# A change to a kernel

A Trainium2 kernel in raw Bass. Each change is traced through the code before it is run; then its result is given, and at the end why.

## The inputs

From the reference program:

~~~python
kernel_name = 'mk_gnn_resnorm_d4_gnn_r64_f253d2'
~~~

The reference program's inputs, by name, type and shape:

~~~text
x: float32 [100000, 32]
src: int32 [25000]
dst: int32 [25000]
edge_attr_3: float32 [25000, 3]
edge_weight: float32 [25000]
L1_gnn_attn_w: float32 [64]
L2_gnn_w1: float32 [1, 64]
L2_gnn_b1: float32 [64]
L2_gnn_w2: float32 [64, 384]
L2_gnn_b2: float32 [384]
L3_gnn_W1: float32 [32, 64]
L3_gnn_b1: float32 [64]
L3_gnn_W2: float32 [64, 32]
L3_gnn_b2: float32 [32]
~~~

## The kernel

This version passes the check below. Parts that the changes do not touch are left out, as marked.

~~~python
from contextlib import ExitStack
from math import factorial, pi, sqrt
import numpy as np
import concourse.bass as bass
from concourse import mybir
F32 = mybir.dt.float32
BF16 = mybir.dt.bfloat16
I32 = mybir.dt.int32
U32 = mybir.dt.uint32
ALU = mybir.AluOpType
ACT = mybir.ActivationFunctionType
AX = mybir.AxisListType
P = 128
D = 32
HID = 64
U = 14
EPS = 1e-5
BIG = 1e30
PARTS = 4
APPNP_STEPS = 10
RW = D + 2
NB = 32
NQ = P // D
C7 = 7
MULT = 8
K1 = 72
K2 = 24
SLOT_BITS = 15
def sizes(n_nodes, n_edges):
    t = -(-n_edges // (P * 2 * U)) * 2 * U
    chunk = P * NB
    return t, P * t, -(-n_nodes // chunk) * chunk
def _cg(j1, j2, j3, m1, m2, m3):
    if m1 + m2 != m3:
        return 0.0
    f = factorial
    pre = sqrt((2 * j3 + 1) * f(j3 + j1 - j2) * f(j3 - j1 + j2) * f(j1 + j2 - j3) / f(j1 + j2 + j3 + 1))
    pre *= sqrt(f(j3 + m3) * f(j3 - m3) * f(j1 - m1) * f(j1 + m1) * f(j2 - m2) * f(j2 + m2))
    s = 0.0
    for k in range(max(0, j2 - j3 - m1, j1 - j3 + m2), min(j1 + j2 - j3, j1 - m1, j2 + m2) + 1):
        s += (-1) ** k / (f(k) * f(j1 + j2 - j3 - k) * f(j1 - m1 - k) * f(j2 + m2 - k)
                          * f(j3 - j2 + m1 + k) * f(j3 - j1 - m2 + k))
    return pre * s
def _real_basis(l):
    a = np.zeros((2 * l + 1, 2 * l + 1), dtype=complex)
    a[l, l] = 1.0
    for m in range(1, l + 1):
        a[l + m, l + m] = (-1) ** m / sqrt(2)
        a[l + m, l - m] = 1.0 / sqrt(2)
        a[l - m, l - m] = 1j / sqrt(2)
        a[l - m, l + m] = -1j * (-1) ** m / sqrt(2)
    return a
def wigner_3j(l1, l2, l3):
    w = np.zeros((2 * l1 + 1, 2 * l2 + 1, 2 * l3 + 1), dtype=complex)
    for m1 in range(-l1, l1 + 1):
        for m2 in range(-l2, l2 + 1):
            if abs(m1 + m2) <= l3:
                w[m1 + l1, m2 + l2, l3 - m1 - m2] = ((-1) ** (l1 - l2 + m1 + m2) / sqrt(2 * l3 + 1)
                                                    * _cg(l1, l2, l3, m1, m2, m1 + m2))
    r = np.einsum("abc,ma,nb,oc->mno", w, _real_basis(l1).conj(), _real_basis(l2).conj(), _real_basis(l3).conj())
    top = r.flat[int(np.argmax(np.abs(r)))]
    return np.real(r / (top / abs(top)))
def gnn_kernel(nc, x, src, dst, dst_next, dst_first, rel, wt_cols, attn_w, w1, b1, w2, b2,
               gcn_w1, gcn_b1, gcn_w2, gcn_b2, ident, upper, out, n_edges):
    E = src.shape[0]
    T = E // P
    NR = out.shape[0] - E
    ROUNDS = NR // (P * NB)
    assert ROUNDS % 2 == 1 and ROUNDS >= 5
    GROUPS = T // U
    NK = NR // P // 8
    R_DIM = w2.shape[1]
# ... lines 73 to 79 left out
    rec = nc.dram_tensor("node_records", (NR + E, RW), F32).ap()
    rec_pairs = rec.rearrange("n (a b) -> (n a) b", b=2)
    feeders = nc.dram_tensor("feeders", (E, 1), F32).ap()
    edge_records = nc.dram_tensor("edge_records", (E, 4), F32).ap()
    short_slots = nc.dram_tensor("short_slots", (NR + E2, 1), F32).ap()
    short_table = nc.dram_tensor("short_table", (E2, D), F32).ap()
    messages = nc.dram_tensor("messages", (E + E2, D), F32).ap()
    tables = [nc.dram_tensor(f"edge_table_{i}", (E, D), F32).ap() for i in range(5)]
    with ExitStack() as ctx:
        def sb(name, shape, dt=F32):
            return ctx.enter_context(nc.sbuf_tensor(name, shape, dt))
        def sem(name):
            return ctx.enter_context(nc.semaphore(name))
        ps = ctx.enter_context(nc.psum_tensor("ps", [P, 8, 512], F32))
        carry = ps[:, 7, :]
        xd = sb("xd", [P, T, D])
        xs = sb("xs", [P, T, D])
        bufA = sb("bufA", [P, T * D])
        bufB = sb("bufB", [P, T * D])
        bufN = sb("bufN", [P, T * D])
        bufG = sb("bufG", [P, T * RW])
        contf = sb("contf", [P, D, T], BF16)
        A_jd = bufA[:].rearrange("p (j d) -> p j d", d=D)
        A_dj = bufA[:].rearrange("p (d j) -> p d j", d=D)
        B_dj = bufB[:].rearrange("p (d j) -> p d j", d=D)
        N_jd = bufN[:].rearrange("p (j d) -> p j d", d=D)
        N_dj = bufN[:].rearrange("p (d j) -> p d j", d=D)
        G_jd = bufG[:, 0:T * D].rearrange("p (j d) -> p j d", d=D)
# ... lines 108 to 128 left out
        dinv_s = sb("dinv_s", [P, T])
        dinv_d = sb("dinv_d", [P, T])
        relv = sb("relv", [P, T, 3])
        ta = sb("ta", [P, T])
        tb = sb("tb", [P, T])
        per_edge4 = sb("per_edge4", [P, 4 * T])
        erec = per_edge4[:].rearrange("p (j r) -> p j r", r=4)
        both = per_edge4[:, 0:2 * T].rearrange("p (r j) -> p r j", r=2)
        tc = per_edge4[:, 2 * T:3 * T]
        td = per_edge4[:, 3 * T:4 * T]
        lnv = sb("lnv", [P, T])
        lnw = sb("lnw", [P, T])
        first2 = sb("first2", [P, 2])
        init2 = sb("init2", [P, 2])
        colmax = sb("colmax", [P, 1])
        diag = sb("diag", [P, P])
        epsc = sb("epsc", [P, 1])
        zeroc = sb("zeroc", [P, 1])
        cand_key = sb("cand_key", [P, K1])
# ... lines 148 to 162 left out
        SW = K2 * D
# ... lines 164 to 166 left out
        id_sb = sb("id_sb", [P, P])
# ... lines 168 to 173 left out
        attn_sb = sb("attn_sb", [P, 2, D])
# ... lines 175 to 177 left out
        gw1_sb = sb("gw1_sb", [P, NQ * HID])
        gw2_sb = sb("gw2_sb", [P, 2, P])
        gb1_sb = sb("gb1_sb", [P, 1])
# ... lines 181 to 188 left out
        DW = NB * D
# ... lines 190 to 202 left out
        copied = [sem(f"copied{i}") for i in range(2)]
# ... lines 204 to 208 left out
        table_ready = sem("table_ready")
        table_stored = sem("table_stored")
        state_ready = sem("state_ready")
        vdone = sem("vdone")
# ... lines 213 to 237 left out
        scaled = sem("scaled")
# ... lines 239 to 246 left out
        dve_tick = sem("dve_tick")
# ... lines 248 to 252 left out
             "d_sq4", "d_var4", "d_rstd4", "d_done", "d_vdone", "d_ln", "d_ln4", "d_st", "d_back"))
        m_t = sem("m_t")
        m_in = sem("m_in")
        m_x = sem("m_x")
        m_h = sem("m_h")
        m_a = sem("m_a")
        m_b = sem("m_b")
        m_o = sem("m_o")
        m_y = sem("m_y")
        conv_open = sem("conv_open")
        wrow_in = [sem(f"wrow_in{i}") for i in range(2)]
        hid_ready = sem("hid_ready")
        hid_free = sem("hid_free")
# ... lines 266 to 268 left out
        LOADS = 15
        def part(c, width=1):
            n = -(-GROUPS // PARTS) * U
            return slice(c * n * width, min((c + 1) * n, T) * width)
        def dense_rounds(engine, step):
            for i in range(2):
                step(i, i, i == 0)
            with engine.Fori(1, ROUNDS // 2) as g:
                for u in range(2):
                    step(2 * g + u, u, False)
        def dense_stored(engine):
            for u in range(2):
                engine.wait_ge(d_out[u], 16 * ((ROUNDS + 1 - u) // 2))
        block = ctx.enter_context(nc.Block())
        @block.sync
        def _(sp):
# ... lines 285 to 306 left out
                def stage(c, h):
                    sp.dma_start(ring_idx[:, h, :], idx[:, bass.ds(c, U)]).then_inc(staged[h], 16)
                def take(g, h):
                    sp.wait_ge(landed[h], 16 * U * (first + g + 1))
                    sp.dma_start(dest[:, bass.ds((2 * g + h) * U * width, U * width)],
                                 ring_rows[:, h, 0:U * width]).then_inc(copied[h], 16)
                    sp.wait_ge(copied[h], 16 * (first + g + 1))
                    sp.sem_inc(sp_tick, 1)
# ... lines 315 to 324 left out
                def stage(c, h):
                    sp.dma_start(ring_idx[:, h, :], idx[:, bass.ds(c, U)]).then_inc(out_staged[h], 16)
                    sp.dma_start(ring_rows[:, h, 0:U * width],
                                 rows[:, bass.ds(c * width, U * width)]).then_inc(out_staged[h], 16)
# ... lines 329 to 337 left out
            H = GROUPS // 2
# ... lines 339 to 395 left out
        def _(pool):
            nc.gpsimd.iota(slot_i[:], pattern=[[1, T]], base=0, channel_multiplier=T).then_inc(iota_done, 1)
            nc.gpsimd.iota(e_slot_i[:], pattern=[[1, K2]], base=0, channel_multiplier=K2).then_inc(iota_done, 1)
            H = GROUPS // 2
            def gather(first, table, width, staged=staged, landed=landed):
                with pool.Fori(0, H) as g:
                    for h in range(2):
                        pool.wait_ge(staged[h], 16 * (first + g + 1))
                        pool.sem_inc(pool_tick, 1)
                        for c in range(U):
                            pool.indirect_dma_start(
                                ring_rows[:, h, c * width:(c + 1) * width], None, table,
                                bass.IndirectOffsetOnAxis(ap=ring_idx[:, h, c:c + 1], axis=0),
                            ).then_inc(landed[h], 16)
            def scatter(first, table, width):
                with pool.Fori(0, H) as g:
                    for h in range(2):
                        pool.wait_ge(out_staged[h], 32 * (first + g + 1))
                        pool.sem_inc(pool_tick, 1)
                        for c in range(U):
                            pool.indirect_dma_start(
                                table, bass.IndirectOffsetOnAxis(ap=ring_idx[:, h, c:c + 1], axis=0),
                                ring_rows[:, h, c * width:(c + 1) * width], None,
                            ).then_inc(scattered[h], 16)
# ... lines 420 to 422 left out
            def fetch(dest, table, idx, cols, landed):
                for c in range(cols):
                    pool.indirect_dma_start(dest(c), None, table,
                                            bass.IndirectOffsetOnAxis(ap=idx[:, c:c + 1], axis=0)).then_inc(landed, 16)
            def put(table, rows, idx, done):
                for c in range(K2):
                    pool.indirect_dma_start(table, bass.IndirectOffsetOnAxis(ap=idx[:, c:c + 1], axis=0),
                                            rows(c), None).then_inc(done, 16)
# ... lines 431 to 462 left out
        def _(pe):
# ... lines 464 to 500 left out
            def hand_on(width, lhs=link_f, tail=None):
                pe.wait_ge(tail_ready, n[0] + 1)
                mm(carry[:, 0:width], lhs[:], tail, start=True, stop=True).then_inc(carry_ready, 1)
                n[0] += 1
# ... lines 505 to 512 left out
            with pe.If(path < K2 + 1):
# ... lines 514 to 518 left out
                pe.wait_ge(s_tail, APPNP_STEPS)
                mm(carry[:, 0:D], link_f[:], tails, start=True, stop=True).then_inc(s_carry, 1)
            with pe.Else():
                with pe.Fori(0, APPNP_STEPS - 1) as it:
                    pe.wait_ge(g_tail, it + 1)
                    mm(carry[:, 0:D], link_f[:], tails, start=True, stop=True).then_inc(g_carry, 1)
            pe.wait_ge(tail_ready, n[0] + 1)
            mm(carry[:, 0:P], ones[:, 0:P], diag[:], start=True, stop=True).then_inc(carry_ready, 1)
            n[0] += 1
            hand_on(2, link_b, first2[:])
            hand_on(1, tail=ta[:, T - 1:T])
            hand_on(D, tail=tails)
            with pe.Fori(0, T // C7 // 2) as i:
                for s in range(2):
                    k = 2 * i + s
                    pe.wait_ge(hid_ready, k + 1)
                    for c in range(C7):
                        before = c - 5 + C7 if c >= 5 else c + 5 if c < 2 else c
                        pe.wait_ge(r_used, k * C7 + before + 1)
                        mm(ps[:, c % 5, 0:R_DIM], hid[s][:, c * P:(c + 1) * P], w2_sb[:],
                           start=True, stop=True).then_inc(r_ready, 1)
                    pe.wait_ge(r_ready, (k + 1) * C7)
                    pe.sem_inc(hid_free, 1)
            hand_on(D, tail=tails)
            hand_on(D, tail=tails)
            for m in range(2):
                with pe.Fori(0, T // 28) as i:
                    k = i + m * (T // 28)
                    pe.wait_ge(m_in, k + 1)
                    pe.wait_ge(m_x, k + 1)
                    for c in range(7):
                        ins = nc.tensor.transpose(ps[:, 0:2, :].rearrange("p a b -> p (a b)")[:, c * P:(c + 1) * P],
                                                  bufB[:, (21 + c) * P:(22 + c) * P], id_sb[:])
                    ins.then_inc(m_t, 1)
                    pe.wait_ge(m_a, k * 2 + 1)
                    xt = bufB[:, 0:7 * P]
                    for s in range(2):
                        for half in range(2):
                            o = half * 448
                            ins = mm(ps[:, 2 + 2 * s + half, 0:448], gw1_sb[:, s * P:(s + 1) * P],
                                     xt[:, o:o + 448], start=True, stop=True)
                    ins.then_inc(m_h, 1)
                    pe.wait_ge(m_a, k * 2 + 2)
                    pe.wait_ge(m_b, k + 1)
                    for c in range(7):
                        for s in range(2):
                            hs = bufB[:, (1 + s) * 7 * P + c * P:(1 + s) * 7 * P + (c + 1) * P]
                            ins = mm(ps[:, c // 4, (c % 4) * P + s * HID:(c % 4) * P + (s + 1) * HID], hs,
                                     gw2_sb[:, s, s * HID:(s + 1) * HID], start=True, stop=True)
                    ins.then_inc(m_o, 1)
            hand_on(D, tail=tails)
        @block.scalar
        def _(act_e):
            A = nc.scalar.activation
            nc.scalar.preload_act_table_set("natural_log_exp_and_others")
            x_rec = x[0:NR, :].rearrange("(k p n) d -> k p n d", k=8, p=P)
# ... lines 575 to 593 left out
            def dense_square(j, u):
                act_e.wait_ge(d_cent, j + 1)
                A(dsq, dy[u], ACT.Square).then_inc(d_sq, 1)
                act_e.dma_start(dx[u], chunk(x_c, j + 2)).then_inc(d_in[u], 16)
            def dense_rstd(n, k, var, ln, rstd, scale, eps):
                act_e.wait_ge(var, n + 1)
                A(stats[:, k, :], stats[:, k, :], ACT.Ln, bias=eps[:, 0:1], scale=scale).then_inc(ln, 1)
                act_e.wait_ge(ln, n + 1)
                A(stats[:, k, :], stats[:, k, :], ACT.Exp, bias=zeroc[:, 0:1], scale=-0.5).then_inc(rstd, 1)
            three = (1 + EPS + EPS * EPS) / D
            def dense_act(i, u, first, more=True):
# ... lines 605 to 613 left out
                act_e.wait_ge(d_hid, i + 1)
                A(dh0, flat2(ps[:, 2:4, :]), ACT.Relu, bias=gb1_sb[:, 0:1]).then_inc(d_relu_a, 1)
                act_e.wait_ge(d_sum, i + 1)
                A(dst_t, flat2(ps[:, 6:8, :]), ACT.Identity, bias=gb2c_col[:, 0:1]).then_inc(d_st, 1)
                act_e.wait_ge(d_back, i + 1)
                A(dsq4, flat2(ps[:, 6:8, :]), ACT.Square).then_inc(d_sq4, 1)
                dense_rstd(i, 2, d_var4, d_ln4, d_rstd4, 1.0 / D, epsc)
            dense_square(0, 0)
# ... lines 622 to 629 left out
            def ln_exp(t):
                A(t, t, ACT.Ln, bias=zeroc[:, 0:1]).then_inc(adone, 1)
                k_in[0] += 1
                act_e.wait_ge(adone, k_in[0])
                return A(t, t, ACT.Exp, bias=zeroc[:, 0:1], scale=-0.5)
            norms = [0]
            def layer_norm(y, tmp):
                n = PARTS * norms[0]
                norms[0] += 1
                def square(c):
                    act_e.wait_ge(centered, n + c + 1)
                    A(tmp[:, part(c, D)], y[:, part(c, D)], ACT.Square).then_inc(squared, 1)
                def rstd(c):
                    v = lnw[:, part(c)]
                    act_e.wait_ge(var_ready, n + c + 1)
                    A(v, v, ACT.Ln, bias=epsc[:, 0:1], scale=1.0 / D).then_inc(adone, 1)
                    k_in[0] += 1
                    act_e.wait_ge(adone, k_in[0])
                    A(v, v, ACT.Exp, bias=zeroc[:, 0:1], scale=-0.5).then_inc(rstd_ready, 1)
                square(0)
                for c in range(1, PARTS):
                    square(c)
                    rstd(c - 1)
                rstd(PARTS - 1)
            act_e.wait_ge(act_in, 1)
            for t in (norm_d, dinv_d, scale_s, dinv_s):
                ins = ln_exp(t[:])
            ins.then_inc(act_out, 1)
            flat = lambda t: t.rearrange("p j d -> p (j d)")
            layer_norm(flat(xd[:]), bufA[:])
            layer_norm(flat(xs[:]), bufA[:])
            act_e.wait_ge(act_in, 2)
            A(tb[:], tb[:], ACT.Exp, bias=zeroc[:, 0:1]).then_inc(act_out, 1)
            layer_norm(flat(xd[:]), bufA[:])
            wt_rows = wt_cols.rearrange("(k c) p -> k (c p)", c=C7)
# ... lines 665 to 668 left out
            for s in range(2):
                act_e.dma_start(wrow[s], wt_rows[s].partition_broadcast(HID)).then_inc(wrow_in[s], 16)
            with act_e.Fori(0, T // C7 // 2) as i:
                for s in range(2):
                    act_e.wait_ge(wrow_in[s], 16 * (i + 1))
                    act_e.wait_ge(hid_free, 2 * i + s + 1)
                    A(hid[s][0:HID, :], wrow[s], ACT.Relu, bias=b1_sb[:, 0:1], scale=w1_sb[:, 0:1]).then_inc(hid_ready, 1)
                    act_e.wait_ge(hid_ready, 2 * i + s + 1)
                    act_e.dma_start(wrow[s], wt_rows[bass.ds(2 * i + s + 2, 1)].rearrange("a c -> (a c)")
                                    .partition_broadcast(HID)).then_inc(wrow_in[s], 16)
            for s in range(2):
                act_e.wait_ge(wrow_in[s], 16 * (T // C7 // 2 + 1))
            layer_norm(flat(xd[:]), bufA[:])
            layer_norm(flat(xs[:]), bufA[:])
            for m, inp in enumerate((bufA[:], flat(xs[:]))):
                if m == 0:
                    act_e.wait_ge(m_x, 1)
                with act_e.Fori(0, T // 28) as i:
                    k = i + m * (T // 28)
                    A(bufB[:, 21 * P:28 * P], inp[:, bass.ds(i * 7 * P, 7 * P)], ACT.Copy).then_inc(m_in, 1)
                    act_e.wait_ge(m_t, k + 1)
                    A(bufB[:, 0:7 * P], ps[:, 0:2, :].rearrange("p a b -> p (a b)")[:, 0:7 * P], ACT.Copy).then_inc(m_a, 1)
                    act_e.wait_ge(m_h, k + 1)
                    A(bufB[:, 7 * P:14 * P].rearrange("p (a b) -> p a b", a=2), ps[:, 2:4, 0:448], ACT.Relu,
                      bias=gb1_sb[:, 0:1]).then_inc(m_a, 1)
            layer_norm(flat(xd[:]), bufA[:])
        @block.vector
        def _(dve):
            V = nc.vector
            done = [0]
            def link(ins):
                done[0] += 1
                ins.then_inc(vdone, 1)
                dve.wait_ge(vdone, done[0])
            def bj(col):
                return col.unsqueeze(2).to_broadcast([P, T, D])
            def bd(col):
                return col.unsqueeze(1).to_broadcast([P, D, T])
            turned = lambda t: t.rearrange("p j d -> p d j")
            flat = lambda t: t.rearrange("p j d -> p (j d)")
            V.memset(gw1_sb[:], 0.0).then_inc(vdone, 1)
            V.memset(gw2_sb[:], 0.0).then_inc(vdone, 1)
            V.memset(ones[:], 1.0).then_inc(vdone, 1)
            V.memset(epsc[:], EPS).then_inc(vdone, 1)
            V.memset(eps3c[:], EPS ** 3 / 1.21).then_inc(vdone, 1)
            V.memset(zeroc[:], 0.0).then_inc(vdone, 1)
            V.memset(cont[:, 0:1], 0.0).then_inc(vdone, 1)
            V.memset(rec_sb[0][:, :, D:RW], 0.0).then_inc(vdone, 1)
            V.memset(rec_sb[1][:, :, D:RW], 0.0).then_inc(vdone, 1)
            done[0] = 9
            dve.wait_ge(vdone, 9)
            dve.sem_inc(consts_ready, 1)
            V.memset(xs[:], 0.0).then_inc(zeros_ready, 1)
# ... lines 722 to 764 left out
            def dense_center(j, u):
                dve.wait_ge(d_in[u], 16 * (j // 2 + 1) if isinstance(j, int) else 8 * (j - u) + 16)
                V.tensor_reduce(stats[:, 0, :], by_node(dx[u]), AX.X, ALU.add).then_inc(d_vdone, 1)
                dve.wait_ge(d_vdone, 2 * j + 1)
                V.tensor_scalar(stats[:, 0, :], stats[:, 0, :], 1.0 / D, None, ALU.mult).then_inc(d_vdone, 1)
                dve.wait_ge(d_vdone, 2 * j + 2)
                V.tensor_tensor(by_node(dy[u]), by_node(dx[u]), over(0), ALU.subtract).then_inc(d_cent, 1)
            def dense_variance(j):
                dve.wait_ge(d_sq, j + 1)
                V.tensor_reduce(stats[:, 1, :], by_node(dsq), AX.X, ALU.add).then_inc(d_var, 1)
            def dense_scale(j, u):
                dve.wait_ge(d_rstd, j + 1)
                V.tensor_tensor(by_node(dy[u]), by_node(dy[u]), over(1), ALU.mult).then_inc(d_y, 1)
# ... lines 778 to 801 left out
            def add_carries(last_step):
                for d in range(D):
                    step = V.scalar_tensor_tensor(out=A_jd[:, :, d], in0=infirst[:], scalar=carry[:, d:d + 1],
                                                  in1=B_dj[:, d, :], op0=ALU.mult, op1=ALU.add)
                    if d < D - 1:
                        step.then_inc(carries_added, 1)
                last_step(step)
                added[0] += D - 1
                dve.wait_ge(carries_added, added[0])
            added = [0]
            def segment_sums():
                V.tensor_tensor_scan(bufB[:], contf[:].rearrange("p d j -> p (d j)"), bufA[:], 0.0,
                                     ALU.mult, ALU.add).then_inc(tail_ready, 1)
                n_carry[0] += 1
                dve.wait_ge(carry_ready, n_carry[0])
                add_carries(link)
            norms = [0]
            def layer_norm(y, tmp, signal=None, before=None):
                n = PARTS * norms[0]
                norms[0] += 1
                def center(c):
                    cols = part(c)
                    if before is not None:
                        before(c)
                    yc = y[:, cols]
                    w = cols.stop - cols.start
                    link(V.tensor_reduce(lnv[:, cols], yc, AX.X, ALU.add))
                    link(V.tensor_scalar(lnv[:, cols], lnv[:, cols], 1.0 / D, None, ALU.mult))
                    V.tensor_tensor(yc, yc, lnv[:, cols].unsqueeze(2).to_broadcast([P, w, D]), ALU.subtract).then_inc(centered, 1)
                def variance(c):
                    cols = part(c)
                    dve.wait_ge(squared, n + c + 1)
                    V.tensor_reduce(lnw[:, cols], tmp[:, cols], AX.X, ALU.add).then_inc(var_ready, 1)
                def scale(c):
                    cols = part(c)
                    yc = y[:, cols]
                    dve.wait_ge(rstd_ready, n + c + 1)
                    ins = V.tensor_tensor(yc, yc, lnw[:, cols].unsqueeze(2).to_broadcast(
                        [P, cols.stop - cols.start, D]), ALU.mult)
                    ins.then_inc(scaled, 1)
                    if signal is not None:
                        dve.wait_ge(scaled, n + c + 1)
                        dve.sem_inc(signal, 1)
                center(0)
                for c in range(1, PARTS):
                    center(c)
                    variance(c - 1)
                    if c > 1:
                        scale(c - 2)
                variance(PARTS - 1)
                scale(PARTS - 2)
                scale(PARTS - 1)
                dve.wait_ge(scaled, n + PARTS)
            def gathered(n):
                for h in range(2):
                    dve.wait_ge(copied[h], 16 * (GROUPS // 2) * (n + 1))
            def from_table():
                mask = act[:].bitcast(U32).unsqueeze(2).to_broadcast([P, T, D])
                link(V.copy_predicated(xs[:], mask, G_jd))
            gathered(1)
            link(V.tensor_scalar(act[:], G_rec[:, :, D + 1], 0.0, None, ALU.is_gt))
            link(V.tensor_tensor(ta[:], G_rec[:, :, D], slotdeg[:, :, 0], ALU.subtract))
            link(V.tensor_tensor(ta[:], ta[:], act[:], ALU.mult))
            link(V.tensor_tensor(ta[:], ta[:], slotdeg[:, :, 0], ALU.add))
            link(V.tensor_copy(src_slot_i[:], ta[:]))
# ... lines 867 to 875 left out
            link(V.tensor_tensor(tb[:], tb[:], act[:], ALU.mult))
            V.tensor_tensor_scan(ta[:], cont[:], act[:], 0.0, ALU.mult, ALU.add).then_inc(tail_ready, 1)
            dve.wait_ge(carry_ready, 3)
            link(V.scalar_tensor_tensor(out=lnv[:], in0=infirst[:], scalar=carry[:, 0:1], in1=ta[:],
                                        op0=ALU.mult, op1=ALU.add))
            dve.sem_inc(feeders_ready, 1)
            def greatest(dest, keys, count):
                for k in range(0, count, 8):
                    link(V.max(dest[:, k:k + 8], keys))
                    if k + 8 < count:
                        link(V.match_replace(keys, dest[:, k:k + 8], keys, 0.0))
# ... lines 887 to 924 left out
                def note(ins):
                    s_done[0] += 1
                    ins.then_inc(s_vdone, 1)
                    dve.wait_ge(s_vdone, s_done[0])
                def sd(col):
                    return col.unsqueeze(1).to_broadcast([P, D, K2])
                def sj(col):
                    return col.unsqueeze(2).to_broadcast([P, K2, D])
# ... lines 933 to 980 left out
                def s_sums(mark, carry_count):
                    V.tensor_tensor_scan(scan2, cont2, msg2, 0.0, ALU.mult, ALU.add).then_inc(s_tail, 1)
                    dve.wait_ge(s_carry, carry_count)
                    mark(V.tensor_tensor(short_dj(tmp2), sd(e_infirst[:]),
                                         carry[:, 0:D].unsqueeze(2).to_broadcast([P, D, K2]), ALU.mult))
                    mark(V.tensor_tensor(short_jd(sum2).rearrange("p j d -> p d j"), short_dj(scan2),
                                         short_dj(tmp2), ALU.add))
                    dve.sem_inc(s_table_ready, 1)
# ... lines 989 to 1001 left out
                    def mark(ins):
                        marks[0] += 1
                        ins.then_inc(s_vdone, 1)
                        dve.wait_ge(s_vdone, s_base + it * s_per + marks[0])
# ... lines 1006 to 1023 left out
            with dve.Else():
                g_per, H = 4, GROUPS // 2
                dve.sem_inc(g_table_ready, 1)
                with dve.Fori(0, APPNP_STEPS - 1) as it:
                    def mark(k):
                        dve.wait_ge(g_vdone, it * g_per + k)
                    for h in range(2):
                        dve.wait_ge(g_copied[h], it * 16 * H + 16 * H)
                    V.tensor_tensor(A_dj, turned(G_jd), bd(scale_s[:]), ALU.mult).then_inc(g_vdone, 1)
                    mark(1)
                    V.scalar_tensor_tensor(out=bufA[:], in0=bufN[:], scalar=0.1, in1=bufA[:],
# ... lines 1035 to 1041 left out
                    mark(3)
                    V.tensor_tensor(A_jd.rearrange("p j d -> p d j"), B_dj, G_dj, ALU.add).then_inc(g_vdone, 1)
                    mark(4)
                    dve.sem_inc(g_table_ready, 1)
            link(V.tensor_scalar(ta[:], norm_d[:], 0.9, None, ALU.mult))
            link(V.tensor_tensor(A_jd, A_jd, bj(ta[:]), ALU.mult))
            link(V.scalar_tensor_tensor(out=flat(xd[:]), in0=flat(xd[:]), scalar=1.1, in1=bufA[:],
                                        op0=ALU.mult, op1=ALU.add))
            layer_norm(xd[:], A_jd, parts_ready)
            def leaf(t):
                link(V.tensor_scalar(flat(t), flat(t), 1.1, None, ALU.mult))
            def carried():
                n_carry[0] += 1
                dve.wait_ge(carry_ready, n_carry[0])
            leaf(xs[:])
            layer_norm(xs[:], A_jd)
            link(V.tensor_tensor(A_jd, xd[:], attn_sb[:, 1, :].unsqueeze(1).to_broadcast([P, T, D]), ALU.mult))
            link(V.tensor_reduce(td[:], A_jd, AX.X, ALU.add))
            gathered(2)
            from_table()
            link(V.tensor_tensor(A_jd, xs[:], attn_sb[:, 0, :].unsqueeze(1).to_broadcast([P, T, D]), ALU.mult))
            link(V.tensor_reduce(tb[:], A_jd, AX.X, ALU.add))
            link(V.tensor_scalar(ta[:], cont[:], -1.0, BIG, ALU.add, ALU.mult))
            link(V.tensor_tensor_scan(tc[:], ta[:], tb[:], -BIG, ALU.add, ALU.max))
            V.tensor_scalar(diag[:], id_sb[:], tc[:, T - 1:T], None, ALU.mult).then_inc(tail_ready, 1)
            carried()
            link(V.tensor_tensor(diag[:], link_b[:], carry[:, 0:P], ALU.mult))
            link(V.tensor_tensor(diag[:], diag[:], nolink[:], ALU.add))
# ... lines 1070 to 1084 left out
            for t in (tb, tc):
                link(V.tensor_tensor(t[:], t[:], td[:], ALU.add))
                link(V.scalar_tensor_tensor(out=t[:], in0=t[:], scalar=0.01, in1=t[:], op0=ALU.mult, op1=ALU.max))
            V.tensor_tensor(tb[:], tb[:], tc[:], ALU.subtract).then_inc(act_in, 1)
            dve.wait_ge(act_out, 2)
            V.tensor_tensor_scan(ta[:], cont[:], tb[:], 0.0, ALU.mult, ALU.add).then_inc(tail_ready, 1)
# ... lines 1091 to 1132 left out
                                 V.scalar_tensor_tensor(out=m, in0=y, scalar=c, in1=m, op0=ALU.mult, op1=ALU.add))
            for t in hid:
                link(V.memset(t[HID:HID + 1, :], 1.0))
            dve.sem_inc(hid_free, 2)
            dve.sem_inc(conv_open, 1)
            layer_norm(xs[:], A_jd)
            link(V.tensor_scalar(ta[:], act[:], -1.0, 1.0, ALU.mult, ALU.add))
            link(V.tensor_tensor(xs[:], xs[:], bj(ta[:]), ALU.mult))
            def rooms(buf, at, *shapes):
                for shape in shapes:
                    size = int(np.prod(shape))
                    assert at + size <= buf.shape[1]
                    yield buf[:, at:at + size]
                    at += size
# ... lines 1147 to 1163 left out
            PER_GROUP = 7
            from_g = gt_flat[:, 0:U * D].rearrange("p (j d) -> p j d", d=D)
            PER = 7 + 6 + 4 * C7 + 4
# ... lines 1167 to 1174 left out
                    def note(ins):
                        cnt[0] += 1
                        ins.then_inc(vdone, 1)
                        return cnt[0]
                    def settle(n=None):
                        dve.wait_ge(vdone, before + (cnt[0] if n is None else n))
# ... lines 1181 to 1245 left out
                        assert cnt[0] == PER_GROUP + (s + 1) * PER, cnt[0]
            done[0] += (PER_GROUP + 2 * PER) * GROUPS
            segment_sums()
            link(V.tensor_tensor(xd[:], xd[:], A_jd, ALU.add))
            layer_norm(xd[:], A_jd, parts_ready)
            layer_norm(xs[:], A_jd)
            gathered(4)
            from_table()
            link(V.tensor_tensor(A_dj, turned(xs[:]), bd(dinv_s[:]), ALU.mult))
            segment_sums()
            link(V.tensor_tensor(G_jd, xd[:], bj(dinv_d[:]), ALU.mult))
            link(V.tensor_tensor(A_jd, A_jd, G_jd, ALU.add))
            link(V.tensor_tensor(A_jd, A_jd, bj(dinv_d[:]), ALU.mult))
            dve.sem_inc(m_x, 1)
            for m, dest in enumerate((bufN[:], flat(xs[:]))):
                with dve.Fori(0, T // 28) as i:
                    k = i + m * (T // 28)
                    dve.wait_ge(m_h, k + 1)
                    V.tensor_scalar(bufB[:, 14 * P:21 * P].rearrange("p (a b) -> p a b", a=2), ps[:, 4:6, 0:448],
                                    gb1_sb[:, 0:1], 0.0, ALU.add, ALU.max).then_inc(m_b, 1)
                    dve.wait_ge(m_o, k + 1)
                    dve.sem_inc(dve_tick, 1)
                    V.tensor_copy(dest[:, bass.ds(i * 28 * D, 28 * D)],
                                  ps[:, 0:2, :].rearrange("p a b -> p (a b)")[:, 0:28 * D]).then_inc(m_x, 1)
                if m == 0:
                    dve.wait_ge(m_x, 1 + T // 28)
                    dve.sem_inc(table_ready, 1)
            dve.wait_ge(m_x, 1 + 2 * (T // 28))
            gathered(5)
            from_table()
            link(V.tensor_tensor(A_dj, turned(xs[:]), bd(dinv_s[:]), ALU.mult))
            segment_sums()
            def result(c):
                cols = part(c)
                w = cols.stop - cols.start
                a, own, x_c = A_jd[:, cols], N_jd[:, cols], xd[:, cols]
                dinv = dinv_d[:, cols].unsqueeze(2).to_broadcast([P, w, D])
                link(V.tensor_tensor(own, own, dinv, ALU.mult))
                link(V.tensor_tensor(a, a, own, ALU.add))
                link(V.tensor_tensor(a, a, dinv, ALU.mult))
                link(V.tensor_tensor(a, a, gb2_row[:].unsqueeze(1).to_broadcast([P, w, D]), ALU.add))
                link(V.tensor_tensor(x_c, x_c, a, ALU.add))
            layer_norm(xd[:], A_jd, state_ready, before=result)
def kernel(x, src, dst, edge_attr_3, edge_weight, L1_gnn_attn_w, L2_gnn_w1, L2_gnn_b1, L2_gnn_w2, L2_gnn_b2,
           L3_gnn_W1, L3_gnn_b1, L3_gnn_W2, L3_gnn_b2):
    import concourse.bacc as bacc
    from concourse.bass_utils import run_bass_kernel_spmd
    x, src, dst, rel, weight = (np.asarray(a) for a in (x, src, dst, edge_attr_3, edge_weight))
    n, e = x.shape[0], src.shape[0]
    T, E, NR = sizes(n, e)
    assert n < NR
    def padded(a, rows, value):
        return np.concatenate([a, np.full((rows - a.shape[0],) + a.shape[1:], value, a.dtype)])
    ends = padded(padded(dst, E, n), E + 1, n + 1)
    arrays = {
        "x": padded(x, NR + 2 * P * NB, 0), "src": padded(src, E, 0),
        "dst": ends[:E], "dst_next": ends[1:], "dst_first": ends[:E:T],
        "rel": padded(rel, E, 1), "wt_cols": padded(padded(weight, E, 0).reshape(P, T).T, T + 2 * C7, 0),
        "attn_w": L1_gnn_attn_w, "w1": L2_gnn_w1, "b1": L2_gnn_b1, "w2": L2_gnn_w2, "b2": L2_gnn_b2,
        "gcn_w1": L3_gnn_W1, "gcn_b1": L3_gnn_b1, "gcn_w2": L3_gnn_W2, "gcn_b2": L3_gnn_b2,
        "ident": np.eye(P, dtype=np.float32),
        "upper": np.triu(np.ones((P, P), np.float32), 1),
    }
    arrays = {f"in_{k}": np.ascontiguousarray(v) for k, v in arrays.items()}
    nc = bacc.Bacc("TRN2", target_bir_lowering=False, num_devices=1)
    args = [nc.dram_tensor(k, v.shape, mybir.dt.from_np(v.dtype), kind="ExternalInput").ap()
            for k, v in arrays.items()]
    out = nc.dram_tensor("out", (NR + E, D), F32, kind="ExternalOutput").ap()
    gnn_kernel(nc, *args, out, e)
    return run_bass_kernel_spmd(nc, [arrays], core_ids=[0]).results[0]["out"][:n]
~~~

## The check

Each version is built for the chip and then run in the instruction-level simulator with its race detector on. The run must end, and the outputs must be finite and agree with the reference within bounds. A version can fail by a data race, a semaphore race, a deadlock, NaN or inf, wrong values, a read of memory that it has not written, or a refusal by the build. The simulator fills memory that was never written with NaN and refuses most reads of bytes that still belong to an earlier tile. The race detector takes semaphore waits and drains, with what follows from them, as order. Queue order serves between TensorE's matmuls and transposes, except in the row-tile case below; on another engine it does not order a compute instruction's write after an earlier compute instruction's read, whatever the distance. It also counts as data races, when nothing orders them, two engines on one PSUM bank and 32-partition quadrant, reads included; two matmuls from different row tiles of one tiling mode into one bank and quadrant; and two Pool instructions in which different Q7 cores both read or both write the same 16 partitions, the cores being counted from each operand's start partition. A wait on an engine's compute instruction covers its earlier compute instructions. Most reads of SBUF or PSUM bytes last written under another tensor's name are refused, padding included.

## Change 1, to the kernel above

~~~diff
--- before.py
+++ after.py
@@ -138,6 +138,7 @@
         td = per_edge4[:, 3 * T:4 * T]
         lnv = sb("lnv", [P, T])
         lnw = sb("lnw", [P, T])
+        leaf = sb("leaf", [P, T])
         first2 = sb("first2", [P, 2])
         init2 = sb("init2", [P, 2])
         colmax = sb("colmax", [P, 1])
@@ -256,6 +257,7 @@
         m_x = sem("m_x")
         m_h = sem("m_h")
         m_a = sem("m_a")
+        m_yt = sem("m_yt")
         m_b = sem("m_b")
         m_o = sem("m_o")
         m_y = sem("m_y")
@@ -541,31 +543,39 @@
                     pe.sem_inc(hid_free, 1)
             hand_on(D, tail=tails)
             hand_on(D, tail=tails)
+            def turn(k):
+                pe.wait_ge(m_in, k + 1)
+                for c in range(7):
+                    ins = nc.tensor.transpose(ps[:, c // 4, (c % 4) * P:(c % 4 + 1) * P],
+                                              bufB[:, (21 + c) * P:(22 + c) * P], id_sb[:])
+                ins.then_inc(m_t, 1)
+            def hidden(k):
+                pe.wait_ge(m_yt, k + 1)
+                for s in range(2):
+                    for half in range(2):
+                        ins = mm(ps[:, 2 + 2 * s + half, 0:448], gw1_sb[:, s * P:(s + 1) * P],
+                                 bufB[:, half * 448:(half + 1) * 448], start=True, stop=True)
+                ins.then_inc(m_h, 1)
+            def product(k):
+                pe.wait_ge(m_a, k + 1)
+                pe.wait_ge(m_b, k + 1)
+                pe.wait_ge(m_x, k + 1)
+                for c in range(7):
+                    for s in range(2):
+                        hs = bufB[:, (1 + s) * 7 * P + c * P:(1 + s) * 7 * P + (c + 1) * P]
+                        ins = mm(ps[:, 6 + c // 4, (c % 4) * P + s * HID:(c % 4) * P + (s + 1) * HID], hs,
+                                 gw2_sb[:, s, s * HID:(s + 1) * HID], start=True, stop=True)
+                ins.then_inc(m_o, 1)
+            M = T // 28
             for m in range(2):
-                with pe.Fori(0, T // 28) as i:
-                    k = i + m * (T // 28)
-                    pe.wait_ge(m_in, k + 1)
-                    pe.wait_ge(m_x, k + 1)
-                    for c in range(7):
-                        ins = nc.tensor.transpose(ps[:, 0:2, :].rearrange("p a b -> p (a b)")[:, c * P:(c + 1) * P],
-                                                  bufB[:, (21 + c) * P:(22 + c) * P], id_sb[:])
-                    ins.then_inc(m_t, 1)
-                    pe.wait_ge(m_a, k * 2 + 1)
-                    xt = bufB[:, 0:7 * P]
-                    for s in range(2):
-                        for half in range(2):
-                            o = half * 448
-                            ins = mm(ps[:, 2 + 2 * s + half, 0:448], gw1_sb[:, s * P:(s + 1) * P],
-                                     xt[:, o:o + 448], start=True, stop=True)
-                    ins.then_inc(m_h, 1)
-                    pe.wait_ge(m_a, k * 2 + 2)
-                    pe.wait_ge(m_b, k + 1)
-                    for c in range(7):
-                        for s in range(2):
-                            hs = bufB[:, (1 + s) * 7 * P + c * P:(1 + s) * 7 * P + (c + 1) * P]
-                            ins = mm(ps[:, c // 4, (c % 4) * P + s * HID:(c % 4) * P + (s + 1) * HID], hs,
-                                     gw2_sb[:, s, s * HID:(s + 1) * HID], start=True, stop=True)
-                    ins.then_inc(m_o, 1)
+                turn(m * M)
+                with pe.Fori(0, M - 1) as i:
+                    k = i + m * M
+                    hidden(k)
+                    turn(k + 1)
+                    product(k)
+                hidden((m + 1) * M - 1)
+                product((m + 1) * M - 1)
             hand_on(D, tail=tails)
         @block.scalar
         def _(act_e):
@@ -633,7 +643,7 @@
                 act_e.wait_ge(adone, k_in[0])
                 return A(t, t, ACT.Exp, bias=zeroc[:, 0:1], scale=-0.5)
             norms = [0]
-            def layer_norm(y, tmp):
+            def layer_norm(y, tmp, in_turn=False):
                 n = PARTS * norms[0]
                 norms[0] += 1
                 def square(c):
@@ -646,6 +656,11 @@
                     k_in[0] += 1
                     act_e.wait_ge(adone, k_in[0])
                     A(v, v, ACT.Exp, bias=zeroc[:, 0:1], scale=-0.5).then_inc(rstd_ready, 1)
+                if in_turn:
+                    for c in range(PARTS):
+                        square(c)
+                        rstd(c)
+                    return
                 square(0)
                 for c in range(1, PARTS):
                     square(c)
@@ -680,18 +695,26 @@
                 act_e.wait_ge(wrow_in[s], 16 * (T // C7 // 2 + 1))
             layer_norm(flat(xd[:]), bufA[:])
             layer_norm(flat(xs[:]), bufA[:])
+            M = T // 28
+            def bring(inp, col):
+                A(bufB[:, 21 * P:28 * P], inp[:, col], ACT.Copy).then_inc(m_in, 1)
+            def turned_out(k):
+                act_e.wait_ge(m_t, k + 1)
+                A(bufB[:, 0:7 * P], flat2(ps[:, 0:2, :])[:, 0:7 * P], ACT.Copy).then_inc(m_yt, 1)
+            def relu(k):
+                act_e.wait_ge(m_h, k + 1)
+                A(bufB[:, 7 * P:14 * P].rearrange("p (a b) -> p a b", a=2), ps[:, 2:4, 0:448], ACT.Relu,
+                  bias=gb1_sb[:, 0:1]).then_inc(m_a, 1)
+            act_e.wait_ge(m_x, 1)
             for m, inp in enumerate((bufA[:], flat(xs[:]))):
-                if m == 0:
-                    act_e.wait_ge(m_x, 1)
-                with act_e.Fori(0, T // 28) as i:
-                    k = i + m * (T // 28)
-                    A(bufB[:, 21 * P:28 * P], inp[:, bass.ds(i * 7 * P, 7 * P)], ACT.Copy).then_inc(m_in, 1)
-                    act_e.wait_ge(m_t, k + 1)
-                    A(bufB[:, 0:7 * P], ps[:, 0:2, :].rearrange("p a b -> p (a b)")[:, 0:7 * P], ACT.Copy).then_inc(m_a, 1)
-                    act_e.wait_ge(m_h, k + 1)
-                    A(bufB[:, 7 * P:14 * P].rearrange("p (a b) -> p a b", a=2), ps[:, 2:4, 0:448], ACT.Relu,
-                      bias=gb1_sb[:, 0:1]).then_inc(m_a, 1)
-            layer_norm(flat(xd[:]), bufA[:])
+                bring(inp, slice(0, 7 * P))
+                with act_e.Fori(0, M - 1) as i:
+                    turned_out(i + m * M)
+                    bring(inp, bass.ds(i * 7 * P + 7 * P, 7 * P))
+                    relu(i + m * M)
+                turned_out((m + 1) * M - 1)
+                relu((m + 1) * M - 1)
+            layer_norm(flat(xd[:]), bufA[:], in_turn=True)
         @block.vector
         def _(dve):
             V = nc.vector
@@ -816,7 +839,7 @@
                 dve.wait_ge(carry_ready, n_carry[0])
                 add_carries(link)
             norms = [0]
-            def layer_norm(y, tmp, signal=None, before=None):
+            def layer_norm(y, tmp, signal=None, before=None, in_turn=False):
                 n = PARTS * norms[0]
                 norms[0] += 1
                 def center(c):
@@ -842,6 +865,13 @@
                     if signal is not None:
                         dve.wait_ge(scaled, n + c + 1)
                         dve.sem_inc(signal, 1)
+                if in_turn:
+                    for c in range(PARTS):
+                        center(c)
+                        variance(c)
+                        scale(c)
+                    dve.wait_ge(scaled, n + PARTS)
+                    return
                 center(0)
                 for c in range(1, PARTS):
                     center(c)
@@ -855,9 +885,29 @@
             def gathered(n):
                 for h in range(2):
                     dve.wait_ge(copied[h], 16 * (GROUPS // 2) * (n + 1))
-            def from_table():
-                mask = act[:].bitcast(U32).unsqueeze(2).to_broadcast([P, T, D])
-                link(V.copy_predicated(xs[:], mask, G_jd))
+            def leaves_only():
+                link(V.tensor_scalar(leaf[:], act[:], -1.0, 1.0, ALU.mult, ALU.add))
+                link(V.tensor_tensor(xs[:], xs[:], bj(leaf[:]), ALU.mult))
+            def from_table(n, steps, then):
+                base = done[0]
+                rows = bufB[:, 0:U * D].rearrange("p (j d) -> p j d", d=D)
+                with dve.Fori(0, GROUPS // 2) as i:
+                    for h in range(2):
+                        group = 2 * i + h
+                        cols = bass.ds(group * U, U)
+                        count = [0]
+                        def step(ins):
+                            count[0] += 1
+                            ins.then_inc(vdone, 1)
+                            dve.wait_ge(vdone, base + group * (steps + 2) + count[0])
+                        dve.wait_ge(copied[h], 16 * (n * (GROUPS // 2) + 1) + 16 * i)
+                        dve.sem_inc(dve_tick, 1)
+                        step(V.tensor_tensor(rows, G_jd[:, cols, :], act[:, cols].unsqueeze(2).to_broadcast([P, U, D]),
+                                             ALU.mult))
+                        step(V.tensor_tensor(xs[:, cols, :], xs[:, cols, :], rows, ALU.add))
+                        then(cols, step)
+                        assert count[0] == steps + 2
+                done[0] += (steps + 2) * GROUPS
             gathered(1)
             link(V.tensor_scalar(act[:], G_rec[:, :, D + 1], 0.0, None, ALU.is_gt))
             link(V.tensor_tensor(ta[:], G_rec[:, :, D], slotdeg[:, :, 0], ALU.subtract))
@@ -1048,19 +1098,19 @@
             link(V.scalar_tensor_tensor(out=flat(xd[:]), in0=flat(xd[:]), scalar=1.1, in1=bufA[:],
                                         op0=ALU.mult, op1=ALU.add))
             layer_norm(xd[:], A_jd, parts_ready)
-            def leaf(t):
-                link(V.tensor_scalar(flat(t), flat(t), 1.1, None, ALU.mult))
             def carried():
                 n_carry[0] += 1
                 dve.wait_ge(carry_ready, n_carry[0])
-            leaf(xs[:])
+            link(V.tensor_scalar(flat(xs[:]), flat(xs[:]), 1.1, None, ALU.mult))
             layer_norm(xs[:], A_jd)
+            leaves_only()
             link(V.tensor_tensor(A_jd, xd[:], attn_sb[:, 1, :].unsqueeze(1).to_broadcast([P, T, D]), ALU.mult))
             link(V.tensor_reduce(td[:], A_jd, AX.X, ALU.add))
-            gathered(2)
-            from_table()
-            link(V.tensor_tensor(A_jd, xs[:], attn_sb[:, 0, :].unsqueeze(1).to_broadcast([P, T, D]), ALU.mult))
-            link(V.tensor_reduce(tb[:], A_jd, AX.X, ALU.add))
+            def source_scores(cols, step):
+                rows = bufB[:, U * D:2 * U * D].rearrange("p (j d) -> p j d", d=D)
+                step(V.tensor_tensor(rows, xs[:, cols, :], attn_sb[:, 0, :].unsqueeze(1).to_broadcast([P, U, D]), ALU.mult))
+                step(V.tensor_reduce(tb[:, cols], rows, AX.X, ALU.add))
+            from_table(2, 2, source_scores)
             link(V.tensor_scalar(ta[:], cont[:], -1.0, BIG, ALU.add, ALU.mult))
             link(V.tensor_tensor_scan(tc[:], ta[:], tb[:], -BIG, ALU.add, ALU.max))
             V.tensor_scalar(diag[:], id_sb[:], tc[:, T - 1:T], None, ALU.mult).then_inc(tail_ready, 1)
@@ -1136,8 +1186,7 @@
             dve.sem_inc(hid_free, 2)
             dve.sem_inc(conv_open, 1)
             layer_norm(xs[:], A_jd)
-            link(V.tensor_scalar(ta[:], act[:], -1.0, 1.0, ALU.mult, ALU.add))
-            link(V.tensor_tensor(xs[:], xs[:], bj(ta[:]), ALU.mult))
+            leaves_only()
             def rooms(buf, at, *shapes):
                 for shape in shapes:
                     size = int(np.prod(shape))
@@ -1249,12 +1298,14 @@
             link(V.tensor_tensor(xd[:], xd[:], A_jd, ALU.add))
             layer_norm(xd[:], A_jd, parts_ready)
             layer_norm(xs[:], A_jd)
-            gathered(4)
-            from_table()
-            link(V.tensor_tensor(A_dj, turned(xs[:]), bd(dinv_s[:]), ALU.mult))
+            leaves_only()
+            link(V.tensor_tensor(N_jd, xd[:], bj(dinv_d[:]), ALU.mult))
+            def weighted(cols, step):
+                step(V.tensor_tensor(A_dj[:, :, cols], turned(xs[:, cols, :]),
+                                     dinv_s[:, cols].unsqueeze(1).to_broadcast([P, D, U]), ALU.mult))
+            from_table(4, 1, weighted)
             segment_sums()
-            link(V.tensor_tensor(G_jd, xd[:], bj(dinv_d[:]), ALU.mult))
-            link(V.tensor_tensor(A_jd, A_jd, G_jd, ALU.add))
+            link(V.tensor_tensor(A_jd, A_jd, N_jd, ALU.add))
             link(V.tensor_tensor(A_jd, A_jd, bj(dinv_d[:]), ALU.mult))
             dve.sem_inc(m_x, 1)
             for m, dest in enumerate((bufN[:], flat(xs[:]))):
@@ -1266,26 +1317,26 @@
                     dve.wait_ge(m_o, k + 1)
                     dve.sem_inc(dve_tick, 1)
                     V.tensor_copy(dest[:, bass.ds(i * 28 * D, 28 * D)],
-                                  ps[:, 0:2, :].rearrange("p a b -> p (a b)")[:, 0:28 * D]).then_inc(m_x, 1)
+                                  ps[:, 6:8, :].rearrange("p a b -> p (a b)")[:, 0:28 * D]).then_inc(m_x, 1)
                 if m == 0:
                     dve.wait_ge(m_x, 1 + T // 28)
                     dve.sem_inc(table_ready, 1)
             dve.wait_ge(m_x, 1 + 2 * (T // 28))
-            gathered(5)
-            from_table()
-            link(V.tensor_tensor(A_dj, turned(xs[:]), bd(dinv_s[:]), ALU.mult))
+            leaves_only()
+            dve.wait_ge(table_stored, 16 * (2 + PARTS * 3))
+            link(V.tensor_tensor(N_jd, N_jd, bj(dinv_d[:]), ALU.mult))
+            from_table(5, 1, weighted)
             segment_sums()
             def result(c):
                 cols = part(c)
                 w = cols.stop - cols.start
                 a, own, x_c = A_jd[:, cols], N_jd[:, cols], xd[:, cols]
                 dinv = dinv_d[:, cols].unsqueeze(2).to_broadcast([P, w, D])
-                link(V.tensor_tensor(own, own, dinv, ALU.mult))
                 link(V.tensor_tensor(a, a, own, ALU.add))
                 link(V.tensor_tensor(a, a, dinv, ALU.mult))
                 link(V.tensor_tensor(a, a, gb2_row[:].unsqueeze(1).to_broadcast([P, w, D]), ALU.add))
                 link(V.tensor_tensor(x_c, x_c, a, ALU.add))
-            layer_norm(xd[:], A_jd, state_ready, before=result)
+            layer_norm(xd[:], A_jd, state_ready, before=result, in_turn=True)
 def kernel(x, src, dst, edge_attr_3, edge_weight, L1_gnn_attn_w, L2_gnn_w1, L2_gnn_b1, L2_gnn_w2, L2_gnn_b2,
            L3_gnn_W1, L3_gnn_b1, L3_gnn_W2, L3_gnn_b2):
     import concourse.bacc as bacc
~~~

### Trace

1. The diff, in order.
   - SBUF tensor `leaf` [P, T] F32 and semaphore `m_yt` are new.
   - TensorE: the two-layer product is split into `turn` (banks 0-1), `hidden` (banks 2-5) and `product` (now banks 6-7). `turn(k+1)` moves ahead of `product(k)`.
   - ScalarE: `bring`, `turned_out` and `relu` follow the same pipeline, and `m_a` now counts once per tile.
   - Both `layer_norm` functions gain `in_turn`.
   - VectorE: `leaves_only` and a per-group `from_table` replace `copy_predicated`. Scores use `bufB`.
   - The self term moves from `G_jd` to `N_jd`. The final copy reads banks 6-7. `table_stored` gains a wait, and `result` loses one multiply.

2. `leaf` costs 4T bytes per partition. The left-out tensors are not known, so no total can be formed; growth is small against six buffers of at least 128T bytes. The old function `leaf` is removed together with its printed call, so `leaf[:]` in `leaves_only` reaches the SBUF tensor. It is written by the first link before the second reads it.

3. TensorE start. `turn(0)` no longer waits for `m_x`. Can it overwrite banks 0-1 while VectorE still uses them? It waits for `m_in >= 1`, raised by `bring`, which follows `act_e.wait_ge(m_x, 1)`. VectorE raises `m_x` after `segment_sums()`, so everything earlier in banks 0-5 and the carry read of bank 7 are finished. The order arrives through ScalarE.

4. Tiles by hand, k=0.
   - `bring(0)` gives `m_in`=1, `turn(0)` gives `m_t`=1, and `turned_out(0)` reads banks 0-1, writes `bufB[:, 0:7P]` and gives `m_yt`=1.
   - `hidden(0)` gives `m_h`=1. `turn(1)` needs `m_in`=2, which `bring(1)` gives right after `turned_out(0)`, with no wait for `product`.
   - `relu(0)` gives `m_a`=1 and VectorE gives `m_b`=1.
   - `product(0)` needs `m_a`, `m_b` and `m_x` at 1 and gives `m_o`=1; the copy makes `m_x`=2.
   No cycle appears.

5. Middle tile, k=5, each reuse.
   - Banks 0-1: `turn(6)` follows `hidden(5)`, which waited for `m_yt >= 6`, so `turned_out(5)` has read them.
   - Banks 2-5: `hidden(6)` follows `product(5)`, which waited for `m_a` and `m_b` at 6, so both engines have read them.
   - Banks 6-7: `product(5)` waits for `m_x >= 6`, which is the initial increment plus copies 0 to 4.
   - `bufB[:, 21P:28P]`: `bring(6)` follows the wait for `m_t >= 6`.
   - `bufB[:, 0:7P]`: `turned_out(6)` follows `relu(5)`, which waited for `m_h >= 6`, so `hidden(5)` has read it.
   - `bufB[:, 7P:21P]`: `relu(6)` and the VectorE write wait for `m_h >= 7`. `hidden(6)` is issued after `product(5)`, and the Trainium skill's TensorE page states that matmuls complete in program order, so its reads are over.

6. Last tile and change of m. The first pass ends with `hidden(M-1)` and `product(M-1)` after M-1 trips. ScalarE ends with `turned_out(M-1)` and `relu(M-1)`, then brings tile 0 of `xs`, making `m_in`=M+1. `turn(M)` waits for exactly that. `bring` had M-1 loop trips at offset `i*7P+7P`, the last starting at (M-1)·7P, inside T·D = M·896. Both passes count M on every semaphore.

7. In place on `xs` at m=1. VectorE writes tile k after `m_o`, which chains back through `m_t` to `m_in`, so the read of tile k is done. `bring(k+1)` touches the next 896 columns, which no copy has written. Ranges are disjoint.

8. Product layout: tile c goes to bank 6+c//4 at (c%4)·128, seven tiles in 896 contiguous flattened columns. The copy reads `ps[:, 6:8, :]` flattened, 0:896. Each group is one matmul with `start=True`; the PSUM page says `first_mm` clears bits and not data, so neighbours keep their values. The later `hand_on` into bank 7 waits for a `tail_ready` that comes after the last copy.

9. `from_table` counts. `take` waits and raises `copied[h]` to 16·(first+g+1). With first = n·H the group wait is 16·(nH+1)+16i: for n=2 and i=0 it is 16·(2H+1), and for i=H-1 it is 16·3H, equal to old `gathered(2)`. Could engines of a later DMA fill a count? The sync engine waits for each copy before its next on that h, so no. `cols` names the same 14 columns that copy wrote.

10. `vdone`: base plus group·(steps+2)+count. With steps=1, group 0 waits for base+1..3 and group 1 for base+4..6. The last is base+3·GROUPS, matching `done[0]`. T is a multiple of 28, so GROUPS is even. Every dependent pair has a wait.

11. Values. For act=1, `xs` times 0 plus G·1 gives the table row. For act=0, `xs` plus G·0 needs finite G. The printed slot formula gives such an edge its own slot value, and tables hold normalised rows (in round 5 the product rows copied to `bufN`), so G is finite. `act` stays 0 or 1 from `is_gt`.

12. `bufB` as scratch. In round 2 its printed users are VectorE; aliases in left-out lines cannot be judged. In round 4 the layer norms before it order ScalarE, and the `carry_ready` wait in `segment_sums` orders TensorE. In round 5 the wait for `m_x >= 1+2M` covers all products and, through them, ScalarE. Strided writes of `A_dj` columns cover all groups before the scan.

13. `N_jd` takes xd·dinv before round 4, is linked, and is read into A before `m_x` is raised; only then is `bufN` rewritten. Moving the later multiply ahead of round 5 creates a question: is the store of `bufN` still reading? The wait for `table_stored >= 16·14` addresses it. Of the layer norms with `parts_ready` two are printed, and ScalarE's GAT norm of `xd` suggests the third, twelve stores; plus two `table_ready` stores makes fourteen. The store lines are left out, so this count is not confirmed, but nothing printed contradicts it. Too high would hang and too low would race.

14. `in_turn`: VectorE does center, variance, scale; ScalarE does square, rstd. For c=0, `centered`, `squared`, `var_ready` and `rstd_ready` pass in turn to n+1. `result(c)` writes only part c of `A_jd` before ScalarE squares into it. The own multiply removed from `result` is done once for all columns. Result: dinv·(A+own·dinv)+bias, as before.

15. The removed `ta` = 1-act and the removed use of `A_jd` in scores have no printed reader. The final `ta` is rewritten in the score section.

16. Weighing: no printed line gives a fault. The riskiest access is the early in-place multiply of `bufN`, closed by `dve.wait_ge(table_stored, 16 * (2 + PARTS * 3))`, with its count resting on unseen stores. The bank reuse is closed by `pe.wait_ge(m_x, k + 1)` in `product`. The forecast is a pass.

Verdict before the run: it passes the check (chance of passing: 85 in 100).

### Result

The version passed the check.

## Why change 1 passed

A near version failed with a data race:

~~~text
RaceCondition: Single-core race (core 0)
WRITE(bufN) without proper synchronization with prior op READ(bufN) that updates table_stored to 224, but this WRITE only waited on table_stored >= 208. The prior op is SDMA packets on HWDGE queue of SP (qSPDynamicHW) engines 0,1,2,3,4,5,6,7,8,9,10,11,12,13,14,15 (#217 on engine 0).
Prior Instruction I-640 :  SP DMACopy wait:S[table_ready]>=2 out=[dt.float32@edge_table_4_set:[[6272, 128], [1, 6272]]] in=[dt.float32@bufN_set:[[6272, 128], [1, 6272]]] queue=qSPDynamicHW mode=Copy oob_is_err=True cce_op=AluOpType.bypass single_packet=False ant_dge_precooked=True  update:S[table_stored]+=16
[cut]
~~~

From that version to this one:

~~~diff
--- before.py
+++ after.py
@@ -1324,4 +1324,5 @@
             dve.wait_ge(m_x, 1 + 2 * (T // 28))
             leaves_only()
+            dve.wait_ge(table_stored, 16 * (2 + PARTS * 3))
             link(V.tensor_tensor(N_jd, N_jd, bj(dinv_d[:]), ALU.mult))
             from_table(5, 1, weighted)
~~~

The riskiest move is the self-term multiply. It used to stand in `result` as `link(V.tensor_tensor(own, own, dinv, ALU.mult))`, after `gathered(5)`. The `copied` waits there likely followed the store of the table being gathered, but the store and gather calls are left out. The change puts `link(V.tensor_tensor(N_jd, N_jd, bj(dinv_d[:]), ALU.mult))` before any round 5 wait on `copied`. It writes `bufN` in place while the SP queue may still be copying `bufN` to `edge_table_4`.

`dve.wait_ge(m_x, 1 + 2 * (T // 28))` covers the product copies, not the store, and `table_ready` merely starts the store. The line that holds is `dve.wait_ge(table_stored, 16 * (2 + PARTS * 3))`, which is 16·14 = 224. The near version lacks exactly that line. Its message names the store I-640, which raises `table_stored` to 224, and says the write to `bufN` had waited for only 208, one store short. The rule comes from the message and from the Trainium skill's DMA page: only the full completion count shows that a DMA has finished.

The PSUM pipeline holds too. `turn(k+1)` follows the `m_yt` wait in `hidden(k)`. `hidden(k+1)` follows the `m_a` and `m_b` waits in `product(k)`. `product(k)` waits for `m_x >= k + 1` before it rewrites banks 6 and 7.

On a chip. No chip run of this version is shown, and a pass in the simulator leaves that open.

The trace in hindsight. Step 13 decided it: it asked whether the store still reads `bufN` and named the wait of 16·14 = 224. Its third `parts_ready` norm stands in left-out lines and was inferred; the near message confirms that I-640 brings `table_stored` to 224, so the count neither hangs nor falls short.

Step 15 is false in "The final `ta` is rewritten in the score section": the removed `ta` write stood after `dve.sem_inc(conv_open, 1)`, later than the score section, so that rewrite comes before it. Left-out lines that might have read `ta` or used `bufB` (steps 12 and 15) stay unseen, but the pass shows no fault from them in the simulator. Step 11's finite table rows also rested partly on left-out lines; the pass supports them for the tested inputs.

To carry over. When an in-place write to a buffer that a DMA stores is moved ahead of the waits that followed that store, check for a wait on the store's own completion semaphore and recount its target over every earlier store on it.
